# A change to a kernel

A Trainium2 kernel in Tile. Each change is traced through the code before it is run; then its result is given, and at the end why.

## The inputs

From the reference program:

~~~python
kernel_name = 'mk_adaln_d1_jaxref_r4_555c22'
~~~

The reference program's inputs, by name, type and shape:

~~~text
L0_attn_x: float32 [4, 512, 512]
L0_attn_Wq: float32 [512, 2048]
L0_attn_bq: float32 [2048]
L0_attn_Wk: float32 [512, 2048]
L0_attn_bk: float32 [2048]
L0_attn_Wv: float32 [512, 2048]
L0_attn_bv: float32 [2048]
L0_attn_Wo: float32 [2048, 512]
L0_attn_bo: float32 [512]
L0_ffn_gate_weight: float32 [8, 512]
L0_ffn_w_gate: float32 [8, 352, 512]
L0_ffn_w_up: float32 [8, 352, 512]
L0_ffn_w_down: float32 [8, 512, 352]
L0_ffn_sw_gate: float32 [704, 512]
L0_ffn_sw_up: float32 [704, 512]
L0_ffn_sw_down: float32 [512, 704]
L0_c: float32 [4, 512]
L0_wmod: float32 [512, 3072]
~~~

## The kernel

This version passes the check below. Parts that the changes do not touch are left out, as marked.

~~~python
from contextlib import ExitStack
import concourse.bass as bass
import concourse.tile as tile
from concourse import mybir
from concourse._compat import with_exitstack
from concourse.masks import make_causal_mask, make_identity
F32 = mybir.dt.float32
AF = mybir.ActivationFunctionType
ALU = mybir.AluOpType
AX = mybir.AxisListType
PSUM = bass.MemoryType.PSUM
P = 128
B, S, D = 4, 512, 512
H, DH = 16, 128
NE, F, NSH = 8, 352, 2
NC = D // P
NTB = S // P
GH = 4
NG = H // GH
HW = S // 2
QT = S // H
FCH = [(0, 128), (128, 128), (256, 96)]
FS = NSH * F
NSC = FS // P
FT = FS - NSC * P
assert 2 * FT == P and NSC == 5
EW = 2 * NC * F + len(FCH) * D
SQ = 4 * 2 * P
FK = 3
FL = FS // 2 - 2 * P
ND = 4
SW = NSC * SQ + NC * P + 4 * FK * HW
EGU = 2 * NC * F
TOPK = 2
CAP = B * S
NT = TOPK * B * S // P + NE - 1
NA = NT - 3
NFILL = 15
NROW = NE * CAP + (NE - 1) * P
I32 = mybir.dt.int32
MASKED = -3.0e38
EPS = 1e-5
SA, CA, GA, SB, CB, GB = range(6)
# ... lines 44 to 62 left out
):
    nc = tc.nc
    qscale = DH**-0.5
    ENG = mybir.EngineType
    const = ctx.enter_context(tc.tile_pool(name="const", bufs=1))
    psum = ctx.enter_context(tc.tile_pool(name="psum", bufs=2, space=PSUM))
    small = ctx.enter_context(tc.tile_pool(name="small", bufs=4))
    work = ctx.enter_context(tc.tile_pool(name="work", bufs=2))
    banks = ExitStack()
    psum2 = banks.enter_context(tc.tile_pool(name="psum2", bufs=1, space=PSUM))
    def bank(tag, name):
        if tag in ("ps", "pt"):
            return psum.tile([P, 512], F32, tag=tag, name=name)
        bufs = {"w": 3, "po": 1}[tag]
        return psum2.tile([P, 512], F32, tag=tag, bufs=bufs, name=name)
    ident = const.tile([P, P], F32, name="ident")
    make_identity(nc, ident)
    cmask = const.tile([P, P], F32, name="cmask")
    make_causal_mask(nc, cmask, mask_val=MASKED)
    ones = const.tile([P, P], F32, name="ones")
    nc.gpsimd.memset(ones, 1.0)
    before = const.tile([P, P], F32, name="before")
    nc.gpsimd.affine_select(
        out=before,
        in_=ones,
        compare_op=ALU.is_gt,
        fill=0.0,
        base=0,
        pattern=[[1, P]],
        channel_multiplier=-1,
    )
    rank = const.tile([P, NE], F32, name="rank")
    slot0 = const.tile([P, NE], F32, name="slot0")
    full = const.tile([P, B * NTB], F32, name="full")
    ltri = const.tile([P, NE, NE], F32, name="ltri")
    tileno = const.tile([P, NT], F32, name="tileno")
# ... lines 99 to 103 left out
    for k in range(B * NTB):
        nc.gpsimd.memset(full[:, k : k + 1], float(k * P))
    for i in range(NT):
        nc.gpsimd.memset(tileno[:, i : i + 1], float(i))
    nothing = const.tile([P, P], F32, name="nothing")
    nc.gpsimd.memset(nothing, 0.0)
    dram = ctx.enter_context(tc.tile_pool(name="dram", bufs=1, space=bass.MemoryType.DRAM))
    xs = dram.tile([NROW, D], F32, name="xs")
    ys = dram.tile([NT * P, D], F32, name="ys")
    cT = const.tile([P, NC, B], F32, name="cT")
    nc.sync.dma_start(out=cT, in_=cond)
    bqT = const.tile([P, H], F32, name="bqT")
    bkT = const.tile([P, H], F32, name="bkT")
    bvT = const.tile([P, H], F32, name="bvT")
    gwT = const.tile([P, NC, NE], F32, name="gwT")
    mod = const.tile([P, 2, NC, B], F32, name="mod")
    hots = [const.tile([P, B * NTB, NE], F32, name=f"hots_{k}") for k in range(TOPK)]
    cw = [const.tile([P, B * NTB], F32, name=f"cw_{k}") for k in range(TOPK)]
    slots = [const.tile([P, B * NTB], I32, name=f"slots_{k}") for k in range(TOPK)]
    at = const.tile([P, B * NTB, NE], F32, name="at")
    seen = const.tile([P, B * NTB + 1, NE], F32, name="seen")
    nc.gpsimd.memset(seen[:, 0, :], 0.0)
    xr = dram.tile([B - 1, P, NTB * D], F32, name="xr")
    h2 = dram.tile([B, P, 4, 2, HW], F32, name="h2")
    xres = {}
    sums = {
        "wq": dram.tile([H // 2, P, 5 * 2 * DH], F32, name="sums_q"),
        "wk": dram.tile([H // 2, P, 5 * 2 * DH], F32, name="sums_k"),
        "wv": dram.tile([NG, P, 5 * 4 * DH], F32, name="sums_v"),
        "wo": dram.tile([NG, P, 2 * 6 * HW], F32, name="sums_o"),
        "ws": dram.tile([NSC, P, 7, 2, P], F32, name="sums_s"),
        "sdn": dram.tile([P, 7, FK, HW], F32, name="sums_d"),
    }
    mod_rows = dram.tile([6, B, D], F32, name="mod_rows")
    cs = small.tile([P, NC, B], F32, tag="cs", bufs=1, name="cs")
    nc.scalar.activation(cs, cT, AF.Silu)
    def load_wmod(pool, tag, sec):
        wm = pool.tile([P, NC, D], F32, tag=tag, bufs=1, name=f"wm_{sec}")
        nc.sync.dma_start(
            out=wm,
            in_=wmod[:, sec * D : (sec + 1) * D].rearrange("(c p) n -> p c n", p=P),
        )
        return wm
    def modulate(sec, wm):
        pm = bank("ps", f"pm_{sec}")[:B, :]
        for c in range(NC):
            nc.tensor.matmul(
                pm, lhsT=cs[:, c, :], rhs=wm[:, c, :], start=(c == 0), stop=(c == NC - 1)
            )
        row = work.tile([B, D], F32, tag="gy", name=f"row_{sec}")
# ... lines 154 to 157 left out
        else:
            sgn = work.tile([B, D], F32, tag="gy", name=f"sgn_{sec}")
# ... lines 160 to 165 left out
        if sec in (SA, CA):
            pt = bank("pt", f"pmt_{sec}")
            for c in range(NC):
                nc.tensor.transpose(
                    pt[:, c * B : (c + 1) * B], row[:, c * P : (c + 1) * P], ident[:B, :B]
                )
            nc.vector.tensor_copy(
                mod[:, sec].rearrange("p c b -> p (c b)"), pt[:, : NC * B]
            )
        else:
            nc.sync.dma_start(out=mod_rows[sec], in_=row)
    def spread(dst, sec, b=None):
        if b is None:
            src = mod_rows[sec].unsqueeze(0).to_broadcast([P, B, D])
        else:
            src = mod_rows[sec, b : b + 1, :].to_broadcast([P, D])
        nc.sync.dma_start(out=dst, in_=src)
    ga_bc = const.tile([P, D], F32, name="ga_bc")
# ... lines 184 to 186 left out
    def normed(b, n, fine=(1,)):
        if n == 1:
            src = xh = late["first"]
        else:
            src = xres[b]
            xh = late["x"]
            rows = late["mod"]
            for t in range(NTB):
                nc.vector.tensor_mul(src[:, t, :], src[:, t, :], ga_bc)
                nc.gpsimd.tensor_add(src[:, t, :], src[:, t, :], xh[:, t, :])
                yield
        mv = small.tile([P, NTB, 2], F32, tag="mv", name=f"mv_{n}_{b}")
        for t in range(NTB):
            st = small.tile([P, 6], F32, tag="st", name=f"st_{n}_{b}_{t}")
            nc.vector.bn_stats(st, src[:, t, :])
            nc.vector.bn_aggr(mv[:, t, :], st)
            if t in fine:
                yield
        rstd = small.tile([P, NTB], F32, tag="rstd", name=f"rstd_{n}_{b}")
        nc.vector.tensor_scalar_add(rstd, mv[:, :, 1], EPS)
        nc.scalar.activation(rstd, rstd, AF.Ln)
        nc.scalar.activation(rstd, rstd, AF.Exp, scale=-0.5)
        idle = n == 2 and b == B - 1
        if idle:
            less = small.tile([P, NTB], F32, tag="less", name=f"less_{n}_{b}")
            nc.vector.scalar_tensor_tensor(
                less, mv[:, :, 0], -1.0, rstd, op0=ALU.mult, op1=ALU.mult
            )
        yield
        for t in range(NTB):
            if not idle:
                nc.vector.tensor_scalar(
                    xh[:, t, :],
                    src[:, t, :],
                    mv[:, t, 0:1],
                    rstd[:, t : t + 1],
                    op0=ALU.subtract,
                    op1=ALU.mult,
                )
            else:
                nc.scalar.activation(
                    xh[:, t, :],
                    src[:, t, :],
                    AF.Identity,
                    bias=less[:, t : t + 1],
                    scale=rstd[:, t : t + 1],
                )
            if n == 2:
                nc.vector.tensor_mul(xh[:, t, :], xh[:, t, :], rows[0])
                nc.gpsimd.tensor_add(xh[:, t, :], xh[:, t, :], rows[1])
            if t in fine:
                yield
        late[b] = xh
    def turned_block(b, n, xh, c):
        pt = bank("pt", f"pln_{n}_{b}_{c}")
        for t in range(NTB):
            nc.tensor.transpose(
                pt[:, t * P : (t + 1) * P], xh[:, t, c * P : (c + 1) * P], ident
            )
        return pt
    def turn(b, c, xh, dst):
        pt = turned_block(b, 1, xh, c)
        kh, c2 = divmod(c, 2)
        dst = dst[:, 2 * kh : 2 * kh + 2, c2, :]
        pt = pt.rearrange("p (s w) -> p s w", s=2)
        scale, shift = mod[:, CA, c, b : b + 1], mod[:, SA, c, b : b + 1]
        if c2 == 0:
            nc.scalar.activation(dst, pt, AF.Identity, bias=shift, scale=scale)
        else:
            nc.vector.tensor_scalar(
                dst, pt, scale, shift, op0=ALU.mult, op1=ALU.add
            )
    def bc(a):
        return a.unsqueeze(2).to_broadcast([P, NTB, NE])
    def route(b, xh):
        def t8(tag):
            return small.tile([P, NTB, NE], F32, tag=tag, bufs=2, name=f"{tag}_{b}")
        def t1(tag):
            return small.tile([P, NTB], F32, tag=tag, bufs=2, name=f"{tag}_{b}")
        sc, red = t8("sc"), t1("red")
        hTs = {}
        def logits(c):
            pl = bank("w", f"prt_{b}_{c}")[:, : NTB * NE]
            for t in range(NTB):
                nc.tensor.matmul(
# ... lines 272 to 278 left out
            if c == 0:
                nc.vector.tensor_copy(sc, pl)
            else:
                nc.vector.tensor_add(sc, sc, pl)
        for c in range(NC):
            pt = turned_block(b, 2, xh, c)
            hTs[c] = work.tile([P, S], F32, tag="gy", name=f"hT_{b}_{c}")
            nc.scalar.copy(hTs[c], pt)
            nc.sync.dma_start(
                out=h2[b, :, c // 2 * 2 : c // 2 * 2 + 2, c % 2, :],
# ... lines 289 to 302 left out
        def top(k):
            best, first = t1(f"m{k}"), t1(f"f{k}")
            hot = hots[k][:, blks, :]
            nc.vector.tensor_reduce(best, sc, AX.X, ALU.max)
            nc.vector.tensor_tensor(hot, sc, bc(best), ALU.is_equal)
            nc.vector.tensor_tensor(
                hot, hot, rank.unsqueeze(1).to_broadcast([P, NTB, NE]), ALU.mult
            )
            nc.vector.tensor_reduce(first, hot, AX.X, ALU.max)
            nc.vector.tensor_tensor(hot, hot, bc(first), ALU.is_equal)
            return best, hot
# ... lines 314 to 332 left out
        if b == B - 1:
            yield
        pr = bank("pt", f"prk_{b}")[:, : NTB * NE]
        nc.tensor.matmul(
            pr, lhsT=before, rhs=hit.rearrange("p t e -> p (t e)"), start=True, stop=False
# ... lines 338 to 352 left out
        for k, hot in ((0, hot1), (1, hot2)):
# ... lines 354 to 357 left out
            for t in range(NTB):
                sent = nc.gpsimd.indirect_dma_start(
# ... lines 360 to 363 left out
                    in_=xh[:, t, :],
                    in_offset=None,
                )
                tc.declare_no_dep(sent.ins, group="sent", reason="no two tokens share a slot")
                tc.add_to_no_dep_group("sent", sent.ins)
        yield
    def plan_tiles(shp):
        late["plan"] = []
        def t(tag, *dims, dt=F32):
            return shp.tile([P, *dims], dt, tag=tag, name=tag)
        def over(a, n):
            return a.unsqueeze(1).to_broadcast([P, n, a.shape[1]])
        def each(a, n):
            return a.unsqueeze(2).to_broadcast([P, a.shape[1], n])
        pn = bank("pt", "pn")[:, :NE]
        nc.tensor.matmul(pn, lhsT=ones, rhs=seen[:, B * NTB, :], start=True, stop=True)
        count = t("count", NE)
# ... lines 381 to 385 left out
        tiles = t("tiles", NE)
# ... lines 387 to 392 left out
        yield
        past = t("past", NT, NE)
        nc.vector.tensor_tensor(past, each(tileno, NE), over(ends, NT), ALU.is_ge)
        which = t("which", NT)
        nc.vector.tensor_reduce(which, past, AX.X, ALU.add)
        nc.vector.tensor_scalar_min(which, which, float(NE - 1))
        expert_of = t("expert_of", NT, dt=I32)
        nc.vector.tensor_copy(expert_of, which)
        yield
# ... lines 402 to 404 left out
        )
        nc.vector.tensor_tensor(past, past, over(step, NT), ALU.mult)
        nc.vector.tensor_reduce(which, past, AX.X, ALU.add)
        nc.vector.scalar_tensor_tensor(
            which, tileno, float(P), which, op0=ALU.mult, op1=ALU.add
        )
        row_of = t("row_of", NT, dt=I32)
        nc.vector.tensor_copy(row_of, which)
        late["plan"] = [expert_of, row_of]
        used = t("used", 1, dt=I32)
        nc.vector.tensor_copy(used, ends[:, NE - 1 :])
        late["used"] = used
        yield
        move = t("move", NE)
# ... lines 419 to 432 left out
    PROD = [(0, 0), (1, 2), (6, 3), (3, 6), (4, 1), (5, 5), (2, 4)]
    def sums_of_a(eng, w):
        eng.tensor_add(w[:, 4], w[:, 2], w[:, 3])
        eng.tensor_sub(w[:, 2], w[:, 0], w[:, 2])
        eng.tensor_sub(w[:, 5], w[:, 4], w[:, 0])
        eng.tensor_sub(w[:, 6], w[:, 1], w[:, 5])
    def sums_of_b(eng, w):
        eng.tensor_sub(w[:, 4], w[:, 3], w[:, 1])
        eng.tensor_sub(w[:, 1], w[:, 1], w[:, 0])
        eng.tensor_sub(w[:, 5], w[:, 3], w[:, 1])
        eng.tensor_sub(w[:, 6], w[:, 5], w[:, 2])
    def most_of_b(eng, w):
        eng.tensor_sub(w[:, 4], w[:, 3], w[:, 1])
        eng.tensor_add(w[:, 5], w[:, 4], w[:, 0])
        eng.tensor_sub(w[:, 6], w[:, 5], w[:, 2])
    def rest_of_b(eng, w):
        eng.tensor_sub(w[:, 1], w[:, 1], w[:, 0])
    att = left.enter_context(tc.tile_pool(name="att", bufs=2))
    wts = right.enter_context(tc.tile_pool(name="wts", bufs=2, side="right"))
    def seven(name, n, mm, take, places=None):
        def product(k):
            w = bank("w", f"w{k}_{name}")[:, :n]
            mm(k - 1, w)
            return w
        def tmp(k):
            if places:
                return places[k]
            return att.tile([P, n], F32, tag=f"{k}_{n}", bufs=1, name=f"{k}_{name}")
        p1, u2, u3 = (tmp(k) for k in ("p1", "u2", "u3"))
        p5 = tmp("p5") if "p5" in take else None
        take["p1"](p1, product(1))
        yield
# ... lines 465 to 471 left out
        if "p5" in take:
            take["p5"](p5, w5)
        take["22"](p5 if "p5" in take else w5, u3)
        u4 = None
        if "u4" in take:
            u4 = tmp("p1")
            take["u4"](u4, p5 if "p5" in take else w5, u2)
        yield
        take["21"](product(4), u3)
        yield
        take["12"](product(3), *((p5, u2) if u4 is None else (u4,)))
    sbk = const.tile([P, H], F32, name="sbk")
    dbk = const.tile([P, H // 2], F32, name="dbk")
    dbq = const.tile([P, H // 2], F32, name="dbq")
    def load_quadrants(tag, src, j, b, n=2 * DH, bufs=2):
        w = wts.tile([P, 7, 2, n // 2], F32, tag=tag, bufs=bufs, name=f"{tag}_{b}_{j}")
        flat = w.rearrange("p q c n -> p (q c n)")
        if b == 0:
            nc.sync.dma_start(out=flat[:, : 4 * n], in_=src[j])
            sums_of_a(nc.gpsimd, w)
        else:
            nc.sync.dma_start(out=flat[:, : 2 * n], in_=src[j, :, : 2 * n])
            nc.sync.dma_start(out=flat[:, 2 * n :], in_=sums[tag][j])
        return w
    def save_sums(tag, j, b, w):
        if b == 0:
            nc.sync.dma_start(
                out=sums[tag][j], in_=w[:, 2:].rearrange("p q c n -> p (q c n)")
            )
    def load_wq(b, j):
        return load_quadrants("wq", wq, j, b)
    def load_wk(b, i):
        return load_quadrants("wk", wk, i, b)
    def load_wv(b, g):
        return load_quadrants("wv", wv, g, b, n=4 * DH, bufs=1)
    def load_wo(b, g):
        w = att.tile([P, 2, 7, HW], F32, tag="wo", bufs=1, name=f"wo_{b}_{g}")
        src = wo[g].rearrange("p (h q n) -> p h q n", h=2, q=4)
        if b == 0:
            nc.sync.dma_start(out=w[:, :, :4], in_=src)
            sums_of_b(nc.gpsimd, w.rearrange("p h q n -> p q h n"))
        else:
            nc.sync.dma_start(out=w[:, :, 0], in_=src[:, :, 0])
            nc.sync.dma_start(
# ... lines 516 to 520 left out
        def mm(i, dst):
            sa, sb_ = PROD[i]
            for c in range(2):
                nc.tensor.matmul(
                    dst,
                    lhsT=w[:, sa, c, :],
                    rhs=h7[b][:, sb_, c, :],
                    start=c == 0,
                    stop=c == 1,
                )
        tokens = qT.rearrange("p (t j) -> p t j", j=H)
        def out(r, s):
            return tokens[:, s * HW : (s + 1) * HW, j + r * (H // 2)]
# ... lines 534 to 552 left out
        def mm(k, dst):
            sa, sb_ = PROD[k]
            for c in range(2):
                nc.tensor.matmul(
                    dst,
                    lhsT=w[:, sa, c, :],
                    rhs=h7[b][:, sb_, c, :],
                    start=c == 0,
                    stop=c == 1,
                )
        def out(r, s):
            return kT[:, r, s * HW : (s + 1) * HW]
        def biased(o, p, bias):
            nc.scalar.activation(o, p, AF.Identity, bias=bias, scale=qscale)
        def add(o, p, u, scale=qscale):
            nc.vector.scalar_tensor_tensor(o, p, scale, u, op0=ALU.mult, op1=ALU.add)
        def u3(o, p, u):
            biased(o, p, dbk[:, i : i + 1])
            nc.gpsimd.tensor_add(o, o, u)
# ... lines 572 to 587 left out
    def halves(a):
        return a.rearrange("p (t n) -> p t n", t=2)
    def project_v(b, g, w, v):
        def mm(k, dst):
            sa, sb_ = PROD[k]
            for t2 in range(2):
                for c in range(2):
                    nc.tensor.matmul(
                        dst[:, t2 * HW : (t2 + 1) * HW],
                        lhsT=h7[b][:, sb_, c, t2 * P : (t2 + 1) * P],
                        rhs=w[:, sa, c, :],
                        start=t2 == 0 and c == 0,
                        stop=t2 == 1 and c == 1,
                    )
        def out(r, s):
            return v[:, 2 * s : 2 * s + 2, r * HW : (r + 1) * HW]
# ... lines 604 to 622 left out
        def mm(k, dst):
            sa, sb_ = PROD[k]
            for t2 in range(2):
                for hp in range(2):
                    nc.tensor.matmul(
                        dst[:, t2 * HW : (t2 + 1) * HW],
                        lhsT=oSs[hp][:, sa, t2 * P : (t2 + 1) * P],
                        rhs=w[:, hp, sb_, :],
                        start=t2 == 0 and hp == 0,
                        stop=t2 == 1 and hp == 1,
                    )
        def into(r, s):
            return xres[b][:, 2 * r : 2 * r + 2, s * HW : (s + 1) * HW]
        def add(eng, r, s, *terms):
            for t in terms:
                eng.tensor_add(into(r, s), into(r, s), halves(t))
        def last(p, p5, u2):
            add(nc.vector, 0, 1, p)
            add(nc.gpsimd, 0, 1, p5, u2)
        def less(p, u3):
            nc.vector.tensor_sub(into(1, 0), into(1, 0), halves(p))
            add(nc.gpsimd, 1, 0, u3)
        def first(p, p1):
            add(nc.vector, 0, 0, p)
            add(nc.gpsimd, 0, 0, p1)
# ... lines 648 to 662 left out
    QO = [i * (i + 1) // 2 * P for i in range(NTB)]
    KO = [0, 512, 896, 1152]
    def scores(name, u, h, qT, kT, prob):
        rsum = small.tile([P, NTB], F32, tag="rsum", name=f"rsum_{name}")
        for i in range(NTB):
            n = (i + 1) * P
            ps = bank("ps", f"ps_{name}_{i}")
            q0 = h * S + i * P
            nc.tensor.matmul(
# ... lines 672 to 678 left out
            nmax = small.tile([P, 1], F32, tag="nmax", name=f"nmax_{name}_{i}")
# ... lines 680 to 689 left out
    def attend(name, u, h, prob, v, oS):
        probT = att.tile([P, 10 * P], F32, tag="probT", bufs=1, name=f"probT_{name}")
        for js in ((0,), (1,), (2, 3)):
            pt = bank("pt", f"ppt_{name}_{js[0]}")
            at = 0
            for j in js:
                for i in range(j, NTB):
                    nc.tensor.transpose(
                        pt[:, at : at + P],
                        prob[:, QO[i] + j * P : QO[i] + (j + 1) * P],
                        ident,
# ... lines 701 to 703 left out
            if js[0] != 1:
                nc.vector.tensor_copy(dst, pt[:, :at])
            else:
                nc.scalar.copy(dst, pt[:, :at])
            yield
        po = bank("po", f"po_{name}")
        for j in range(NTB):
            nc.tensor.matmul(
# ... lines 712 to 725 left out
    h7, late = {}, {}
    def load_first(b):
        late["first"] = work.tile([P, NTB, D], F32, tag="xh", bufs=1, name=f"xh_1_{b}")
        nc.sync.dma_start(
            out=late["first"], in_=x[b].rearrange("(t p) d -> p t d", p=P)
        )
    def open_out(b):
        xres[b] = work.tile([P, NTB, D], F32, tag="xres", bufs=1, name=f"xres_{b}")
        nc.sync.dma_start(
            out=xres[b], in_=bo.unsqueeze(1).to_broadcast([P, NTB, D])
        )
    def load_for_second(b):
        late["x"] = work.tile([P, NTB, D], F32, tag="xh", bufs=1, name=f"xh_2_{b}")
        nc.sync.dma_start(out=late["x"], in_=x[b].rearrange("(t p) d -> p t d", p=P))
        spread(ga_bc, GA, b)
        late["mod"] = [
            work.tile([P, D], F32, tag=f"rows{k}", bufs=1, name=f"rows{k}_{b}")
            for k in range(2)
        ]
        spread(late["mod"][0], CB, b)
        spread(late["mod"][1], SB, b)
# ... lines 747 to 754 left out
    def quadrants(b):
        h7[b] = att.tile([P, 7, 2, HW], F32, tag="h7", bufs=1, name=f"h7_{b}")
        for c in range(NC):
            turn(b, c, late["first"], h7[b])
            if c == NC - 1:
                sums_of_b(nc.vector, h7[b])
            else:
                yield
    NGB = B * NG
    kTs, vs, oSs, wos, qTs = {}, {}, {}, {}, {}
    def next_k(G, q):
        b, g = divmod(G, NG)
        kTs[G, q] = att.tile(
            [P, 2, S], F32, tag=f"kT{q}", bufs=2 - q, name=f"kT_{b}_{g}_{q}"
        )
        i = 2 * G + q
        w = wk_t.pop(0)
        save_sums("wk", i, b, w)
        yield from project_k(b, 2 * g + q, w, kTs[G, q])
        if i + 2 < 2 * NGB:
            wk_t.append(load_wk(*divmod(i + 2, H // 2)))
    def next_q(b, j):
        if j == 0:
            qTs[b] = att.tile([P, H * S], F32, tag="qT", bufs=1, name=f"qT_{b}")
        w = wq_t.pop(0)
        save_sums("wq", j, b, w)
        yield from project_q(b, j, w, qTs[b])
        i = b * (H // 2) + j + 2
        if i < B * (H // 2):
            wq_t.append(load_wq(*divmod(i, H // 2)))
    def queries(b):
        return in_order(*(next_q(b, j) for j in range(H // 2)))
    def next_v(G):
        b, g = divmod(G, NG)
        vs[G] = att.tile([P, NTB, GH * DH], F32, tag="v", bufs=1, name=f"v_{G}")
        w = wv_t.pop(0)
        save_sums("wv", g, b, w)
        yield from project_v(b, g, w, vs[G])
        if G + 1 < NGB:
            wv_t.append(load_wv(*divmod(G + 1, NG)))
    def next_o(G):
        b, g = divmod(G, NG)
        w = wos.pop(G)
        if b == 0:
            nc.sync.dma_start(
                out=sums["wo"][g].rearrange("p (h q) -> p h q", h=2),
                in_=w[:, :, 1:].rearrange("p h q n -> p h (q n)"),
            )
        yield from project_out(b, g, oSs.pop(G), w)
        if (G + 1) % NG:
            wos[G + 1] = load_wo(*divmod(G + 1, NG))
    def first_half(G, u, prob):
        b, g = divmod(G, NG)
        yield from scores(f"{G}_{u}", u, g * GH + u, qTs[b], kTs[G, u // 2], prob)
    def second_half(G, u, prob):
        if u % 2 == 0:
            oSs.setdefault(G, []).append(
                att.tile([P, 7, HW], F32, tag="oS", bufs=3, name=f"oS_{G}_{u}")
            )
        h = G % NG * GH + u
        yield from attend(f"{G}_{u}", u, h, prob, lambda: vs[G], oSs[G][-1])
    def second_norm(b):
        yield from normed(b, 2)
        nc.sync.dma_start(out=xr[b], in_=xres[b].rearrange("p t d -> p (t d)"))
        yield
        yield from route(b, late[b])
    def shared_sums():
        n = HW // ND
        for k in range(NSC):
            w = wts.tile([P, 7, 2, P], F32, tag="wq", name=f"ws_sums_{k}")
# ... lines 825 to 831 left out
        for k in range(ND):
            w = wts.tile([P, 7 * 2 * P], F32, tag="wq", name=f"sdn_sums_{k}")
# ... lines 834 to 843 left out
    def by_turns(*gens):
        gens = list(gens)
        while gens:
            for gen in list(gens):
                if next(gen, gens) is gens:
                    gens.remove(gen)
                yield
    def in_order(*gens):
        for gen in gens:
            while next(gen, gens) is not gens:
                yield
            yield
    def steps(gen, n):
        for k in range(n):
            next(gen)
            if k + 1 < n:
                yield
    def weave(main, n, fill, count):
        done = 0
        for k in range(n):
            next(main, None)
            while done * n < count * (k + 1):
                done += 1
                next(fill, None)
    def weave_at(main, plan, fill, side=None, spots=()):
        for k, n in enumerate(plan):
            next(main)
            for _ in range(n):
                next(fill)
            if k in spots:
                next(side)
        assert next(main, main) is main
    def drain(gen):
        for _ in gen:
            pass
    SEVEN = 7
    def rest_of_modulation():
        secs = (GA, SB, CB, GB)
        wm = load_wmod(work, "xh", secs[0])
        for k, sec in enumerate(secs):
            yield
            yield
            modulate(sec, wm)
            if k + 1 < len(secs):
                wm = load_wmod(work, "xh", secs[k + 1])
    PLANS = [
# ... lines 890 to 894 left out
    FIRST = [
# ... lines 896 to 900 left out
    OPENING = [
# ... lines 902 to 906 left out
    LAST = PLANS[:3] + [(0,) * 8]
    with tc.manual_schedule(engines={ENG.PE, ENG.DVE, ENG.Activation, ENG.SP}):
# ... lines 909 to 917 left out
        drain(next_k(0, 0))
        fill = by_turns(next_v(0), rest_of_modulation())
        weave(queries(0), 8 * SEVEN, fill, 18)
        drain(fill)
        pending, prepare = None, shared_sums()
        for G in range(NGB):
            b, g = divmod(G, NG)
            if G == 0:
                plans, fill = FIRST, in_order(next_k(G, 1), next_k(G + 1, 0))
            elif g == 0:
                plans = OPENING
                fill = in_order(next_o(G - 1), next_k(G, 1), next_k(G + 1, 0))
            elif G == NGB - 1:
                plans, fill = LAST, in_order(next_k(G, 1), next_v(G), next_o(G - 1))
            else:
                plans = PLANS
                fill = in_order(
                    next_k(G, 1), next_v(G), next_o(G - 1), next_k(G + 1, 0)
                )
            for u in range(GH):
                prob = att.tile([P, 10 * P], F32, tag="prob", name=f"prob_{G}_{u}")
                parts = [first_half(G, u, prob)]
                if pending is not None:
                    parts.append(second_half(*pending))
                pending = (G, u, prob)
# ... lines 943 to 954 left out
                elif g == 3 and u == 2 and b + 1 < B:
                    side = in_order(quadrants(b + 1))
                    spots = (0, 1, 3, 5)
                main = by_turns(*parts)
                next(parts[0])
                weave_at(main, plans[u], fill, side if spots else None, spots)
                if (G, u) == (NGB - 1, 1):
                    right.close()
                    shp = right.enter_context(
                        tc.tile_pool(name="shared", bufs=1, side="right")
                    )
                    ws = [
                        shp.tile([P, 7, 2, P], F32, tag=f"ws{k}", name=f"ws{k}")
                        for k in range(NSC)
                    ]
                    wst = shp.tile([P, NC, P], F32, name="wst")
# ... lines 971 to 976 left out
                if g == 3 and u == 3 and b + 1 < B:
                    long = in_order(second_half(*pending), next_v(G + 1))
                    weave(queries(b + 1), 8 * SEVEN, long, 4 + SEVEN)
                    pending = None
                if b == B - 1 and g < 3:
                    next(prepare, None)
                if b + 1 < B:
                    if (g, u) == (2, 0):
                        load_first(b + 1)
                if (g, u) == (0, 1):
                    wos[G] = load_wo(b, 0)
                if (g, u) == (0, 2 if b > 0 else 1):
                    open_out(b)
                if (g, u) == (3, 2):
                    load_for_second(b)
                if G == 1 and u == 0:
                    nc.sync.dma_start(
                        out=ys[NA * P :, :].rearrange("(p n) (c w) -> p (n c) w", p=P, w=P),
                        in_=nothing.unsqueeze(1).to_broadcast([P, (NT - NA) * NC, P]),
                    )
                k, n = GH * G + u - 1, NROW // P // NFILL
                if 0 <= k < NFILL:
                    nc.sync.dma_start(
                        out=xs[k * n * P : (k + 1) * n * P, :].rearrange(
                            "(p n) (c w) -> p (n c) w", p=P, w=P
                        ),
                        in_=nothing.unsqueeze(1).to_broadcast([P, n * NC, P]),
                    )
        drain(second_half(*pending))
        drain(next_o(NGB - 1))
    left.close()
    moe = left.enter_context(tc.tile_pool(name="moe", bufs=2, reuse_waits="tile"))
    gb_bc = moe.tile([P, B, D], F32, tag="gb_bc", bufs=1, name="gb_bc")
    sdn = moe.tile([P, 7, FK, HW], F32, tag="sdn", bufs=1, name="sdn")
    half = B // 2
    h2s, hids = {}, {}
    phase = []
    wdn = [moe.tile([P, EW - EGU], F32, tag=f"wdn{j}", bufs=1, name=f"wdn{j}") for j in range(2)]
    for b in range(half):
        h2s[b] = moe.tile([P, 7, 2, HW], F32, tag="h2", name=f"h2s_{b}")
    wgu = [moe.tile([P, EGU], F32, tag=f"wgu{j}", bufs=1, name=f"wgu{j}") for j in range(2)]
    def load_h2(b):
        if b not in h2s:
            h2s[b] = moe.tile([P, 7, 2, HW], F32, tag="h2", name=f"h2s_{b}")
        nc.sync.dma_start(
            out=h2s[b][:, :4].rearrange("p q c n -> p (q c n)"),
            in_=h2[b].rearrange("p q c n -> p (q c n)"),
        )
    def flat_of(a):
        return a.rearrange("p q c n -> p (q c n)")
    gate = wgu[1][:, : 2 * S].rearrange("p (b n) -> p b n", b=2)
    up = wgu[0][:, 3 * S : 5 * S].rearrange("p (b n) -> p b n", b=2)
    AT = {0: (0, 0), 1: (1, 0), 2: None, 3: (0, 2), 4: (1, 2)}
    def open_hidden(b):
        hids[b] = phase[-1].tile([P, 2, 4, FK, HW], F32, tag="hid", bufs=1, name=f"hid_{b}")
        nc.gpsimd.memset(hids[b][FL:, :, :, 1, :], 0.0)
    def halves2(a):
        return a.rearrange("p b (s n) -> p b s n", s=2)
    def shared_tail(b):
        pt = bank("w", f"pst_{b}")
        for c in range(NC):
            nc.tensor.matmul(
                pt,
                lhsT=wst[:, c, :],
                rhs=h2s[b][:, c // 2 * 2 : c // 2 * 2 + 2, c % 2, :],
                start=(c == 0),
                stop=(c == NC - 1),
            )
        sg = gate[:, b % 2]
        nc.scalar.activation(sg[FT:, :], pt[:FT, :], AF.Silu)
        for k in range(2):
            rows = slice(FT + k * FT // 2, FT + (k + 1) * FT // 2)
            nc.vector.tensor_mul(
                hids[b // 2 * 2][FT:FL, b % 2, k::2, 1, :],
                halves(sg[rows]),
                halves(pt[rows]),
            )
    def shared_hidden(b, k):
        def mm(i, dst):
            sa, sb_ = PROD[i]
            for n in range(2):
                for c in range(2):
                    nc.tensor.matmul(
                        dst[:, n * HW : (n + 1) * HW],
                        lhsT=ws[k][:, sa, c, :],
                        rhs=h2s[b + n][:, sb_, c, :],
                        start=(n == 0 and c == 0),
                        stop=(n == 1 and c == 1),
                    )
        def out(a, s):
            return a[:, :, s * HW : (s + 1) * HW]
        def first(p, p1):
            nc.vector.tensor_add(out(gate, 0), halves(p), halves(p1))
            nc.scalar.activation(out(gate, 0), out(gate, 0), AF.Silu)
        def last(p, u4):
            nc.vector.tensor_add(out(gate, 1), halves(p), halves(u4))
            nc.scalar.activation(out(gate, 1), out(gate, 1), AF.Silu)
        yield from seven(
            f"s_{b}_{k}",
            S,
            mm,
            {
                "p1": lambda o, p: nc.scalar.copy(o, p),
                "u2": lambda o, p, u: nc.vector.tensor_add(o, p, u),
                "11": first,
                "u3": lambda o, p, u: nc.vector.tensor_add(o, p, u),
                "22": lambda p, u3: nc.vector.tensor_add(out(up, 1), halves(p), halves(u3)),
                "u4": lambda o, p, u2: nc.vector.tensor_add(o, p, u2),
                "21": lambda p, u3: nc.vector.tensor_sub(out(up, 0), halves(u3), halves(p)),
                "12": last,
            },
            {key: wgu[0][:, n * S : (n + 1) * S] for n, key in enumerate(("p1", "u2", "u3"))},
        )
    def keep_hidden(b, k):
        hid, g, u = hids[b], halves2(gate), halves2(up)
        if AT[k] is not None:
            kh, kc = AT[k]
            nc.vector.tensor_mul(hid[:, :, kh::2, kc, :], g, u)
            return
        for kh in range(2):
            rows = slice(kh * FT, (kh + 1) * FT)
            nc.vector.tensor_mul(hid[:FT, :, kh::2, 1, :], g[rows], u[rows])
    def hidden_slots(b, n):
        if n == 1:
            place = flat_of(h2s[b + 1])
            places = [place[:, q * FK * HW : (q + 1) * FK * HW] for q in range(3)]
        else:
            x1, x2 = wdn if b == 0 else [flat_of(w) for w in ws[:2]]
            places = [x1[:, : FK * HW], x1[:, FK * HW : 2 * FK * HW], x2[:, : FK * HW]]
        return [hids[b][:, n, q] for q in range(4)] + [
            q.rearrange("p (c n) -> p c n", c=FK) for q in places
        ]
    def hidden_sums(slots7, cs):
        a11, a12, a21, a22, s4, s5, s6 = (a[:, cs] for a in slots7)
        nc.vector.tensor_add(s4, a21, a22)
        yield
        nc.vector.tensor_sub(s5, s4, a11)
        yield
        nc.vector.tensor_sub(a21, a11, a21)
        yield
        nc.vector.tensor_sub(s6, a12, s5)
        yield
    def shared_down(b, n, slots7):
        bn = b + n
        def mm(i, dst):
            sa, sb_ = PROD[i]
            for t2 in range(2):
                for c in range(FK):
                    rows = FL if c == 1 else P
                    nc.tensor.matmul(
                        dst[:, t2 * HW : (t2 + 1) * HW],
                        lhsT=slots7[sa][:rows, c, t2 * P : (t2 + 1) * P],
                        rhs=sdn[:rows, sb_, c, :],
                        start=(t2 == 0 and c == 0),
                        stop=(t2 == 1 and c == FK - 1),
                    )
        def gb(s):
            return gb_bc[:, bn, s * HW : (s + 1) * HW].unsqueeze(1).to_broadcast([P, 2, HW])
        def sy():
            return halves(work.tile([P, D], F32, tag="gy", name=f"sy_{bn}"))
        def into(r, s):
            return xres[bn][:, 2 * r : 2 * r + 2, s * HW : (s + 1) * HW]
        def add(r, s, *terms, sub=None):
            if b >= half:
                if sub is not None:
                    nc.vector.tensor_sub(into(r, s), into(r, s), halves(sub))
                for a in terms:
# ... lines 1144 to 1152 left out
            y = sy()
            if sub is not None:
                nc.vector.tensor_sub(y, halves(terms[0]), halves(sub))
            else:
                nc.vector.tensor_add(y, halves(terms[0]), halves(terms[1]))
            nc.vector.tensor_mul(y, y, gb(s))
            nc.vector.tensor_add(into(r, s), into(r, s), y)
        def u4(o, p, u2):
            nc.vector.tensor_add(o, p, u2)
            if b >= half:
                nc.vector.tensor_add(into(0, 1), into(0, 1), halves(o))
        def last(p, u4):
            add(0, 1, p, *(() if b >= half else (u4,)))
        places = {
            key: flat_of(h2s[b])[:, q * S : (q + 1) * S] for q, key in enumerate(("p1", "u2", "u3"))
# ... lines 1168 to 1193 left out
                yield
        keep_hidden(b, NSC - 1)
        drain(hidden_sums(slots7, slice(2, 3)))
        more = hidden_slots(b, 1)
        sums7 = hidden_sums(more, slice(0, 3))
        for n, _ in enumerate(in_order(shared_down(b, 0, slots7))):
            if 1 < n < 6:
                next(sums7)
            yield
        yield from in_order(shared_down(b, 1, more))
    NSEV = NSC * SEVEN
    expert = {}
    def other(i):
        if i < 2 or i >= NA:
            return {}
        return dict(
            cond=expert[i] != expert[i - 2]
        )
    def load_in(i):
        expert[i] = e = nc.sync.value_load(
            late["plan"][0][0:1, i : i + 1], min_val=0, max_val=NE - 1
        )
        nc.sync.dma_start(
            out=wgu[i % 2],
            in_=wexp[bass.ds(e, 1), :, :EGU].rearrange("o p w -> p (o w)"),
            **other(i),
        )
    def load_rows(i):
        r = nc.sync.value_load(late["plan"][1][0:1, i : i + 1], min_val=0, max_val=NROW - P)
        if "xt" not in late:
            late["xt"] = moe.tile([P, NTB, D], F32, tag="xr1", bufs=1, name="xt")
        xt = late["xt"][:, i % 3, :]
        nc.sync.dma_start(out=xt, in_=xs[bass.ds(r, P), :])
        return xt
    def load_down(i):
        e = expert[i]
        nc.sync.dma_start(
            out=wdn[i % 2],
            in_=wexp[bass.ds(e, 1), :, EGU:].rearrange("o p w -> p (o w)"),
            **other(i),
        )
    def tile_in(i, xt):
        pt = bank("pt", f"pxt_{i}")
        for c in range(NC):
            nc.tensor.transpose(
                pt[:, c * P : (c + 1) * P], xt[:, c * P : (c + 1) * P], ident
            )
        xT = phase[-1].tile([P, NC, P], F32, tag="xT", name=f"xT_{i}")
        nc.vector.tensor_copy(xT.rearrange("p c s -> p (c s)"), pt)
        return xT
    def tile_hidden(i, xT):
        pg = bank("w", f"pgt_{i}")
        pu = bank("ps", f"put_{i}")
        for k, ps in enumerate((pg, pu)):
            for c in range(NC):
                at = (k * NC + c) * F
                nc.tensor.matmul(
                    ps[:, :F],
                    lhsT=xT[:, c, :],
                    rhs=wgu[i % 2][:, at : at + F],
                    start=(c == 0),
                    stop=(c == NC - 1),
                )
        sg = phase[-1].tile([P, F], F32, tag="tsg", name=f"tsg_{i}")
        nc.scalar.activation(sg, pg[:, :F], AF.Silu)
        ht = phase[-1].tile([P, F], F32, tag="ht", name=f"ht_{i}")
        nc.vector.tensor_mul(ht, sg, pu[:, :F])
        return ht
    def tile_turn(i, ht):
        pt = bank("pt", f"pht_{i}")
        for k, (f0, fn) in enumerate(FCH):
            nc.tensor.transpose(pt[:fn, k * P : (k + 1) * P], ht[:, f0 : f0 + fn], ident)
        hT_t = phase[-1].tile([P, len(FCH), P], F32, tag="hTt", name=f"hTt_{i}")
        nc.vector.tensor_copy(
            hT_t[:, 0:2, :].rearrange("p k s -> p (k s)"), pt[:, : 2 * P]
        )
        nc.scalar.copy(hT_t[:96, 2, :], pt[:96, 2 * P : 3 * P])
        return hT_t
    def tile_down(i, hT_t):
        py = bank("po", f"pyt_{i}")
        for k, (_, fn) in enumerate(FCH):
            nc.tensor.matmul(
                py,
                lhsT=hT_t[:fn, k, :],
                rhs=wdn[i % 2][:fn, k * D : (k + 1) * D],
                start=(k == 0),
                stop=(k == len(FCH) - 1),
            )
        yt = phase[-1].tile([P, D], F32, tag="yt", name=f"yt_{i}")
        nc.scalar.copy(yt, py)
        return yt
    def keep(i, yt):
        nc.sync.dma_start(out=ys[i * P : (i + 1) * P, :], in_=yt)
    def finish(bt):
        b, t = divmod(bt, NTB)
        nc.sync.dma_start(out=out[b, t * P : (t + 1) * P, :], in_=xres[b][:, t, :])
    y_sb = {}
    def fetch(n, bt):
        if n % 2 == 0:
            place = wdn[n // 2 % 2][:, : TOPK * D]
        else:
            if "y" not in late:
                late["y"] = work.tile([P, 2, TOPK * D], F32, tag="xh", bufs=1, name="y_sb")
            place = late["y"][:, n // 2 % 2, :]
        y_sb[n] = place.rearrange("p (k d) -> p k d", k=TOPK)
        for k in range(TOPK):
            nc.gpsimd.indirect_dma_start(
                out=y_sb[n][:, k, :],
                out_offset=None,
                in_=ys,
                in_offset=bass.IndirectOffsetOnAxis(ap=late["plan"][2][k][:, bt : bt + 1], axis=0),
            )
    def combine(n, bt):
        b, t = divmod(bt, NTB)
        x_t, (y1, y2) = xres[b][:, t, :], (y_sb[n][:, k, :] for k in range(TOPK))
        w1, w2 = (cw[k][:, bt : bt + 1] for k in range(TOPK))
        if b >= half:
            nc.vector.scalar_tensor_tensor(x_t, y1, w1, x_t, op0=ALU.mult, op1=ALU.add)
            yield
            nc.vector.scalar_tensor_tensor(x_t, y2, w2, x_t, op0=ALU.mult, op1=ALU.add)
            return
        nc.scalar.mul(y1, y1, w1)
        yield
        nc.vector.scalar_tensor_tensor(y2, y2, w2, y1, op0=ALU.mult, op1=ALU.add)
        nc.vector.tensor_mul(y2, y2, gb_bc[:, b, :])
        nc.gpsimd.tensor_add(x_t, x_t, y2)
        finish(bt)
    def divided():
        load_xr(2, moe, "xr0")
        rgb = phase[-1].tile([P, 2, D], F32, tag="rgb", bufs=1, name="rgb")
        for n in range(2):
            for c in range(NC):
                cols = slice(c * P, (c + 1) * P)
                nc.vector.reciprocal(rgb[:, n, cols], gb_bc[:, half + n, cols])
                yield
        for b in range(half, B):
            for t in range(NTB):
                nc.gpsimd.tensor_mul(xres[b][:, t, :], xres[b][:, t, :], rgb[:, b - half, :])
                yield
    with tc.manual_schedule(engines={ENG.PE, ENG.DVE, ENG.Activation, ENG.SP}):
        load_h2(0)
        load_h2(1)
        nc.sync.dma_start(out=sdn, in_=sums["sdn"])
        spread(gb_bc, GB)
        def load_xr(b, pool, tag):
            xres[b] = pool.tile([P, NTB, D], F32, tag=tag, bufs=1, name=f"xr_{b}")
            nc.sync.dma_start(out=xres[b].rearrange("p t d -> p (t d)"), in_=xr[b])
        def open_phase(name):
            while phase:
                phase.pop()
                parts.close()
            phase.append(parts.enter_context(tc.tile_pool(name=name, bufs=2)))
        parts = ExitStack()
        open_phase("half1")
        load_xr(0, moe, "xr0")
        open_hidden(0)
        shared_tail(0)
        sums_of_b(nc.gpsimd, h2s[0])
        shared_tail(1)
        sums_of_b(nc.vector, h2s[1])
        def slots_found():
            yield from in_order(normed(B - 1, 2, (0, 1, 2)))
            for _ in range(4):
                yield
            yield from in_order(route(B - 1, late[B - 1]))
            late["steps"] = plan_tiles(shp)
            for _ in range(4):
                next(late["steps"])
                yield
            next(late["steps"])
            yield
        main, fill = shared(0), slots_found()
        for _ in range(NSEV):
            next(main)
            next(fill, None)
        drain(fill)
        load_xr(1, work, "xh")
        next(main)
        load_in(0)
        load_in(1)
        for _ in range(SEVEN - 1):
            next(main)
        load_down(0)
        load_down(1)
        xts = {0: load_rows(0), 1: load_rows(1)}
        drain(main)
        for b in range(half):
            nc.sync.dma_start(out=xr[b], in_=xres[b].rearrange("p t d -> p (t d)"))
        open_phase("tiles")
        turned = {0: tile_in(0, xts.pop(0))}
        flat, ready = {}, divided()
        for i in range(NA + 1):
            if i < NA:
                ht = tile_hidden(i, turned.pop(i))
                if i + 2 < NA:
                    load_in(i + 2)
                    xts[i + 2] = load_rows(i + 2)
                if i + 1 < NA:
                    turned[i + 1] = tile_in(i + 1, xts.pop(i + 1))
            if i >= 1:
                yt = tile_down(i - 1, flat.pop(i - 1))
                if i + 1 < NA:
                    load_down(i + 1)
                keep(i - 1, yt)
            if i < NA:
                flat[i] = tile_turn(i, ht)
            next(late["steps"], None)
            if i == 4:
                load_h2(2)
                load_h2(3)
            if i >= 6:
                next(ready, None)
            if i == 8:
                most_of_b(nc.gpsimd, h2s[2])
                most_of_b(nc.gpsimd, h2s[3])
        used = nc.values_load(
            late["used"][0:1, 0:1],
            min_val=0,
            max_val=NT,
        )
        with tc.If(used > NA):
            for i in range(NA, NT):
                load_in(i)
                xt = load_rows(i)
                load_down(i)
                ht = tile_hidden(i, tile_in(i, xt))
                keep(i, tile_down(i, tile_turn(i, ht)))
        open_phase("half2")
        order = [bt for b in (0, 2, 3, 1) for bt in range(b * NTB, (b + 1) * NTB)]
        open_hidden(2)
        load_xr(0, moe, "xr1")
        shared_tail(2)
        shared_tail(3)
        rest_of_b(nc.gpsimd, h2s[2])
        rest_of_b(nc.gpsimd, h2s[3])
        for m in range(4):
            fetch(m, order[m])
        def combined():
            for m, bt in enumerate(order):
                if m == 3 * NTB:
                    load_xr(1, moe, "xr1")
                yield from combine(m, bt)
                if m + 4 < len(order):
                    fetch(m + 4, order[m + 4])
                yield
        main, fill = shared(2), combined()
        weave(main, 4, iter(()), 0)
        weave(main, NSEV - 6, fill, 6 * NTB)
        weave(main, 5, iter(()), 0)
        weave(main, 2 * SEVEN - 2, fill, 2 * NTB)
        drain(main)
        drain(fill)
        parts.close()
    banks.close()
    left.close()
    right.close()
def kernel(**inputs):
    import numpy as np
    import concourse.bacc as bacc
    from concourse.bass_utils import run_bass_kernel_spmd
    a = {k.removeprefix("L0_"): np.asarray(v) for k, v in inputs.items()}
    def per_head(v):
        return v.reshape(H, DH).T
    def by_chunk(w):
        e, k, n = w.shape
        c = -(-k // P)
        full = np.zeros((e, c * P, n), w.dtype)
        full[:, :k] = w
        return full.reshape(e, c, P, n).transpose(0, 2, 1, 3).reshape(e, P, c * n)
    def chunked(w):
        return w.T.reshape(NC, P, w.shape[0]).transpose(1, 0, 2)
    def by_quadrant(w, r):
        n = w.shape[-1]
        w = w.reshape(2, 2, P, 2, r, n)
        return w.transpose(4, 2, 3, 0, 1, 5).reshape(r, P, 8 * n)
    def downs_by_quadrant(w):
        m, r, h = FT, NSC * P, FT // 2
        rows = [
            [(0, P), (2 * P, m), (r, h), (3 * P, P)],
            [(P, P), (2 * P + m, m), (r + h, h), (4 * P, P)],
        ]
        q = np.zeros((2, FK, P, 2, HW), w.dtype)
        for k, (first, mid, tail, last) in enumerate(rows):
            for c, p, (n0, n) in ((0, 0, first), (1, 0, mid), (1, m, tail), (2, 0, last)):
                q[k, c, p : p + n] = w[n0 : n0 + n].reshape(n, 2, HW)
        q = q.transpose(2, 0, 3, 1, 4).reshape(P, 4 * FK, ND, HW // ND)
        return q.transpose(0, 2, 1, 3).reshape(P, 4 * FK * HW)
    wk_h = a["attn_Wk"].reshape(D, H, DH)
    wv_h = a["attn_Wv"].reshape(D, H, DH)
    wo_h = a["attn_Wo"].reshape(H, DH, D)
    given = {
        "x": a["attn_x"],
        "wq": by_quadrant(a["attn_Wq"].reshape(D, 2, H // 2, DH), H // 2),
        "wk": by_quadrant(
            wk_h.reshape(D, H // 2, 2, DH).transpose(0, 2, 1, 3), H // 2
        ),
        "wv": by_quadrant(
            wv_h.reshape(D, NG, 2, 2 * DH).transpose(0, 2, 1, 3), NG
        ),
        "wo": wo_h.reshape(NG, 2, 2, DH, 2, HW)
# ... lines 1494 to 1510 left out
        "wshr": np.concatenate(
            [
# ... lines 1513 to 1517 left out
                by_chunk(
                    np.concatenate(
                        [a["ffn_sw_gate"].T[:, NSC * P :], a["ffn_sw_up"].T[:, NSC * P :]], 1
                    )[None]
                )[0],
                downs_by_quadrant(a["ffn_sw_down"].T),
# ... lines 1524 to 1529 left out
    for name, v in given.items():
        v = np.ascontiguousarray(v)
        arrays[f"in_{name}_dram"] = v
        args.append(
            nc.dram_tensor(
# ... lines 1535 to 1537 left out
    args.append(nc.dram_tensor("out_0_dram", (B, S, D), F32, kind="ExternalOutput").ap())
# ... lines 1539 to 1543 left out
~~~

## The check

Each version is built for the chip and then run in the instruction-level simulator with its race detector on. The run must end, and the outputs must be finite and agree with the reference within bounds. A version can fail by a data race, a semaphore race, a deadlock, NaN or inf, wrong values, a read of memory that it has not written, or a refusal by the build. The simulator fills memory that was never written with NaN and refuses most reads of bytes that still belong to an earlier tile. Tile gives a tile its slot at its first write; tiles of one tag take their slots in the order in which the code first writes them, while other ready work may be reordered; a deadlock over slots is found when the kernel is built.

## Change 1, to the kernel above

~~~diff
--- before.py
+++ after.py
@@ -1032,7 +1032,7 @@
         nc.gpsimd.memset(hids[b][FL:, :, :, 1, :], 0.0)
     def halves2(a):
         return a.rearrange("p b (s n) -> p b s n", s=2)
-    def shared_tail(b):
+    def tail_products(b):
         pt = bank("w", f"pst_{b}")
         for c in range(NC):
             nc.tensor.matmul(
@@ -1042,6 +1042,8 @@
                 start=(c == 0),
                 stop=(c == NC - 1),
             )
+        return pt
+    def shared_tail(b, pt):
         sg = gate[:, b % 2]
         nc.scalar.activation(sg[FT:, :], pt[:FT, :], AF.Silu)
         for k in range(2):
@@ -1241,8 +1243,8 @@
         xT = phase[-1].tile([P, NC, P], F32, tag="xT", name=f"xT_{i}")
         nc.vector.tensor_copy(xT.rearrange("p c s -> p (c s)"), pt)
         return xT
-    def tile_hidden(i, xT):
-        pg = bank("w", f"pgt_{i}")
+    def tile_hidden(i, xT, pg=None):
+        pg = bank("w", f"pgt_{i}") if pg is None else pg
         pu = bank("ps", f"put_{i}")
         for k, ps in enumerate((pg, pu)):
             for c in range(NC):
@@ -1347,9 +1349,9 @@
         open_phase("half1")
         load_xr(0, moe, "xr0")
         open_hidden(0)
-        shared_tail(0)
+        shared_tail(0, tail_products(0))
         sums_of_b(nc.gpsimd, h2s[0])
-        shared_tail(1)
+        shared_tail(1, tail_products(1))
         sums_of_b(nc.vector, h2s[1])
         def slots_found():
             yield from in_order(normed(B - 1, 2, (0, 1, 2)))
@@ -1390,6 +1392,8 @@
                     xts[i + 2] = load_rows(i + 2)
                 if i + 1 < NA:
                     turned[i + 1] = tile_in(i + 1, xts.pop(i + 1))
+            if i == NA:
+                tails = [tail_products(b) for b in range(half, B)]
             if i >= 1:
                 yt = tile_down(i - 1, flat.pop(i - 1))
                 if i + 1 < NA:
@@ -1403,34 +1407,32 @@
                 load_h2(3)
             if i >= 6:
                 next(ready, None)
+            if i == 12:
+                used = nc.values_load(late["used"][0:1, 0:1], min_val=0, max_val=NT)
             if i == 8:
                 most_of_b(nc.gpsimd, h2s[2])
                 most_of_b(nc.gpsimd, h2s[3])
-        used = nc.values_load(
-            late["used"][0:1, 0:1],
-            min_val=0,
-            max_val=NT,
-        )
         with tc.If(used > NA):
+            pg = bank("w", "pgt")
             for i in range(NA, NT):
                 load_in(i)
                 xt = load_rows(i)
                 load_down(i)
-                ht = tile_hidden(i, tile_in(i, xt))
+                ht = tile_hidden(i, tile_in(i, xt), pg)
                 keep(i, tile_down(i, tile_turn(i, ht)))
         open_phase("half2")
-        order = [bt for b in (0, 2, 3, 1) for bt in range(b * NTB, (b + 1) * NTB)]
+        order = [bt for b in (0, 2, 1, 3) for bt in range(b * NTB, (b + 1) * NTB)]
         open_hidden(2)
         load_xr(0, moe, "xr1")
-        shared_tail(2)
-        shared_tail(3)
+        shared_tail(2, tails[0])
+        shared_tail(3, tails[1])
         rest_of_b(nc.gpsimd, h2s[2])
         rest_of_b(nc.gpsimd, h2s[3])
         for m in range(4):
             fetch(m, order[m])
         def combined():
             for m, bt in enumerate(order):
-                if m == 3 * NTB:
+                if m == NTB + 2:
                     load_xr(1, moe, "xr1")
                 yield from combine(m, bt)
                 if m + 4 < len(order):
@@ -1440,7 +1442,7 @@
         weave(main, 4, iter(()), 0)
         weave(main, NSEV - 6, fill, 6 * NTB)
         weave(main, 5, iter(()), 0)
-        weave(main, 2 * SEVEN - 2, fill, 2 * NTB)
+        weave(main, SEVEN - 2, fill, 2 * NTB)
         drain(main)
         drain(fill)
         parts.close()
~~~

### Trace

1. The diff, hunk by hunk.
 - `shared_tail` splits into `tail_products(b)` (PE into a "w" bank; reads `wst` and `h2s[b]`) and `shared_tail(b, pt)` (ACT and DVE read that bank; write `gate`, `hids`).
 - `tile_hidden` takes an optional `pg`.
 - half1 calls become `shared_tail(0, tail_products(0))`, and the same for 1.
 - At `i == NA` the tails of images 2 and 3 are multiplied, before `tile_down(NA - 1)`.
 - `values_load` of `late["used"]` moves from after the loop to `i == 12`.
 - Inside `tc.If` one bank "pgt" of tag "w" serves all three trips.
 - `order` becomes images 0, 2, 1, 3; `load_xr(1, moe, "xr1")` moves from m = 12 to m = 6.
 - The last weave shrinks from 12 main steps to 5, with 8 fill steps still.

2. half1. Each product is still followed by its reads, in the same program order: tail 0, `sums_of_b` on `h2s[0]`, tail 1, `sums_of_b` on `h2s[1]`. Nothing moves here.

3. Do the early tails read the right bytes of `h2s[2]` and `h2s[3]`? The operand is `h2s[b][:, c // 2 * 2 : c // 2 * 2 + 2, c % 2, :]`, which is quadrants 0 to 3. `load_h2(2)` and `load_h2(3)` at `i == 4` write `[:, :4]`. At `i == 8`, `most_of_b` writes only `w[:, 4]`, `w[:, 5]` and `w[:, 6]`. The call that alters quadrant 1 is `rest_of_b`, `eng.tensor_sub(w[:, 1], w[:, 1], w[:, 0])`, still after the `If`. The tails at i = 36 therefore see the raw quadrants, as before. `wst` sits in `shp`, which closes only at the final `right.close()`; its load is left out, but half1 already reads it.

4. Banks of tag "w". NT = 2·2048/128 + 7 = 39, so NA = 36. The tag has 3 slots. First writes run ..., pgt_33, pgt_34, pgt_35, pst_2, pst_3, pgt, then the products of `shared(2)`. Two slots stay held by the tails across the `If`. Would three separate `pgt` tiles there want a slot the tails keep? They would, but the diff makes a single `pg`, which takes the third slot. Its predecessor's last reader is the Silu of `tile_hidden(35)`, issued before the `If`. Trips 36, 37 and 38 write the same tile: `start=(c == 0)` opens each group, and the Skill's PSUM page says that such a first matmul clears the bits over the bank and overwrites, so no sum of the earlier trip stays.

5. Does reuse of `pg` race? Trip 37's first matmul must follow trip 36's `nc.scalar.activation(sg, pg[:, :F], AF.Silu)`. Both name one tile, so the write-after-read is tracked and gets a semaphore. The Silu does not depend on any later PE instruction, so there is no cycle. `pu` keeps its two "ps" slots.

6. Does holding the tails block PE later? `w1_s_2_0` is the next "w" tile after `pgt`. It needs a slot that is released by the `If` or by `shared_tail(2, tails[0])`. That helper runs on ACT and DVE, after the `If`, and writes `gate` (in `wgu[1]`) and `hids[2]`; its inputs are products issued before the `If`. No PE instruction of `shared(2)` feeds it. The order is acyclic. On the skipped path `pgt` is not written, and the tails are untouched by either path.

7. Operands of the split helper: ACT reads `pt[:FT, :]` and writes `sg[FT:, :]`, with FT = 704 − 640 = 64; DVE reads rows 64 to 95 in two pieces of 32. The partitions and memories are the old ones. One bank holds 512 fp32, the matmul width S = 512.

8. Moved `values_load`. Is `late["used"]` set by i = 12? `late["plan"] = [expert_of, row_of]` and `late["used"] = used` lie in the same stretch of `plan_tiles`, with no yield between, and `load_in(0)` already indexes the plan before the loop. The `used` tile is in `shp`, and no printed line writes it again. The value is held from trip 12 to 36 on the engines; `expert[i]` values are likewise kept past their load and compared two trips later. One more live register per engine is small.

9. New order against `xres`. m 0–3 is image 0, 4–7 image 2, 8–11 image 1, 12–15 image 3. `xres[1]` at entry still names the old "xh" tile, whose slot goes to `y_sb`, so image 1 must be reloaded before its first combine. The load is at m = 6, the first combine at m = 8. Good. Slot "xr1" (one buffer) goes from xt to xr_0 to xr_1. The last users of xr_0 are the Pool add and `finish(bt)` DMA at m = 3, all issued before m = 6; the load on SP waits for them. `xr[1]` in DRAM was stored after `drain(main)` of half1.

10. Fetch slots: `fetch(m + 4)` follows `combine(m)`; m and m + 4 share parity and `n // 2 % 2`, so 0 and 4 share `wdn[0]`. Only the `bt` indices differ. `hidden_slots` for b = 2 uses `ws[:2]` and `h2s[3]`, not `wdn`.

11. The real question: are images 2 and 3 combined before `shared_down` scales and stores them? `add` for b >= half is partly left out, so the scaling is not guessed at. Each tile is two fill steps. The first 24 fill steps, spread over main steps 5–33, cover images 0, 2, 1. Image 3 gets the last 8.

12. Main count. `load_in(0)` and `load_in(1)`, which overwrite `gate` and `up`, follow 36 nexts of `shared(0)`, and `load_down(0)`, which overwrites `slots7` storage, follows 42. So 35 steps are hidden products, 36–42 are `shared_down(b, 0)`, 43–49 are `shared_down(b, 1)`.

13. Last weave: 4 + 29 + 5 = 38 done, then main 39–43. After each main step, fills reach 2, 4, 5, 7, 8. Step 43 is the first step of image 3's `shared_down`; fill 8, the second multiply-add of image 3's last tile, comes after it. Does step 43 touch `xres[3]`? `seven` begins with `take["p1"](p1, product(1))` and then `yield`, so the step writes only `p1`, which `places` puts in `h2s[b]`. The takes that reach `into(r, s)` come at step 44 or later. All combines of image 3 are thus issued first on DVE. Additions before or after each other commute up to rounding.

14. `drain(main)` then runs 44–49, and `drain(fill)` ends the generator. `divided()` needs 16 yields and gets 31 nexts, so `xres[2]` and `xres[3]` are ready before half2.

15. Weighing: no fault is found. The riskiest new access is image 3's last combine, issued after step 43; the line that closes it is `take["p1"](p1, product(1))` followed by `yield`. The next riskiest is the tails held across the `If`, closed by `pg = bank("w", "pgt")`. What remains is the left-out part of `shared_down` and `shared`. The forecast is a pass.

Verdict before the run: it passes the check (chance of passing: 87 in 100).

### Result

The version passed the check. It also gave the right result on a Trainium2 chip.

## Why change 1 passed

A near version deadlocked:

~~~text
DeadlockException: Deadlock detected!
Tile pgt_36_11769 (needed by I-11740, BassTileConditionalBlock from kernel.py::1415) is waiting for a slot of tag 'w' of pool 'psum2' (bufs=3); only 2 of that tag's slots are held (by pst_2_11723, pst_3_11728), but this control-flow block can't start until as many are free as its body uses.
If the tiles on a line above must be live at the same time, raise bufs= for their tag or give some of them another tag.
  line 1540, in kernel: with tile.TileContext(nc) as tc:
~~~

From that version to this one:

~~~diff
--- before.py
+++ after.py
@@ -1244,6 +1244,6 @@
         nc.vector.tensor_copy(xT.rearrange("p c s -> p (c s)"), pt)
         return xT
-    def tile_hidden(i, xT):
-        pg = bank("w", f"pgt_{i}")
+    def tile_hidden(i, xT, pg=None):
+        pg = bank("w", f"pgt_{i}") if pg is None else pg
         pu = bank("ps", f"put_{i}")
         for k, ps in enumerate((pg, pu)):
@@ -1414,9 +1414,10 @@
                 most_of_b(nc.gpsimd, h2s[3])
         with tc.If(used > NA):
+            pg = bank("w", "pgt")
             for i in range(NA, NT):
                 load_in(i)
                 xt = load_rows(i)
                 load_down(i)
-                ht = tile_hidden(i, tile_in(i, xt))
+                ht = tile_hidden(i, tile_in(i, xt), pg)
                 keep(i, tile_down(i, tile_turn(i, ht)))
         open_phase("half2")
@@ -1442,5 +1443,5 @@
         weave(main, NSEV - 6, fill, 6 * NTB)
         weave(main, 5, iter(()), 0)
-        weave(main, 2 * SEVEN - 2, fill, 2 * NTB)
+        weave(main, SEVEN - 2, fill, 2 * NTB)
         drain(main)
         drain(fill)
~~~

The change was most likely to break at slots of tag "w", which has `"w": 3`. `tails = [tail_products(b) for b in range(half, B)]` now takes two of them before `tc.If(used > NA)`, and they free only when `shared_tail(2, tails[0])` and `shared_tail(3, tails[1])`, after the block, have read them. The block is left with one slot.

The rule comes from the message: the block "can't start until as many are free as its body uses". The near version opens a fresh `bank("w", f"pgt_{i}")` in each of the trips 36, 37 and 38, so its body uses more than the one free slot. The message names `pgt_36_11769` as waiting, with `pst_2_11723` and `pst_3_11728` as holders. The block waits for the tails, and their readers come after the block.

This version writes `pg = bank("w", "pgt")` once and passes it to `tile_hidden`, so the body uses one slot. Reuse is sound in the code: `start=(c == 0)` opens each sum, and the Skill's PSUM page says such a matmul overwrites; trip 37's write and trip 36's Silu read name one tile, which Tile orders.

The passing kernel needed no such limit, because its tails were multiplied after the `If`. The near version's longer last weave was not what its run reported; its own effect is not run.

The trace in hindsight. The forecast was right. Step 4 decided it: three separate `pgt` tiles would want a slot that the tails keep, and the single `pg` takes the third. It lacked the rule that the block waits as a whole for its body's slots, which the message supplies.

Step 7 is false: "DVE reads rows 64 to 95 in two pieces of 32". With FT = 64, `rows` is 64 to 95 for k = 0 and 96 to 127 for k = 1; 64 to 95 is the range written in `hids`.

Steps 11 to 13 rested on left-out parts of `shared_down`, `seven` and `shared`; the pass settles that this placing of image 3's combines gives right values.

To carry over. When tiles are made to live across a `tc.If`, count the slots of their tag that the block's body uses against those left free, since by the message the block waits for all of them before it starts.
